# A change to a kernel

A Trainium2 kernel in Tile for eight cores. Each change is traced through the code before it is run; then its result is given, and at the end why.

## The inputs

From the reference program:

~~~python
kernel_name = 'mk_vit_tower_d1_tok_img1024_r4_9b05f6'
~~~

The reference program's inputs, by name, type and shape, before any split over the cores:

~~~text
x: bfloat16 [32, 3, 96, 96]
L0_tok_W: bfloat16 [256, 768]
L0_tok_b: bfloat16 [256]
L0_tok_cls_token: bfloat16 [1, 1, 256]
L0_tok_pos_embedding: bfloat16 [1, 37, 256]
L0_attn_Wq: bfloat16 [256, 256]
L0_attn_bq: bfloat16 [256]
L0_attn_Wk: bfloat16 [256, 256]
L0_attn_bk: bfloat16 [256]
L0_attn_Wv: bfloat16 [256, 256]
L0_attn_bv: bfloat16 [256]
L0_attn_Wo: bfloat16 [256, 256]
L0_attn_bo: bfloat16 [256]
L0_attn_gamma: bfloat16 [256]
L0_attn_beta: bfloat16 [256]
L0_ffn_switch_w: bfloat16 [256, 8]
L0_ffn_switch_b: bfloat16 [8]
L0_ffn_w1: bfloat16 [8, 256, 1024]
L0_ffn_b1: bfloat16 [8, 1024]
L0_ffn_w2: bfloat16 [8, 1024, 256]
L0_ffn_b2: bfloat16 [8, 256]
~~~

## The kernel

This version passes the check below.

~~~python
import contextlib
import numpy as np
from concourse import mybir
import concourse.bass as bass
BF = mybir.dt.bfloat16
F16 = mybir.dt.float16
F32 = mybir.dt.float32
AL = mybir.AluOpType
AF = mybir.ActivationFunctionType
AX = mybir.AxisListType
NEG = -1e30
CAP = 64
def input_shard_spec():
    return {"x": (("core_a", "core_b", "hbm"), None, None, None)}
def _consts():
    import ml_dtypes
    cols = {}
    parts = []
    off = 0
    def add(name, a):
        nonlocal off
        full = np.zeros((128, a.shape[1]), np.float32)
        full[: a.shape[0]] = a
        cols[name] = (off, a.shape[0], a.shape[1])
        parts.append(full)
        off += a.shape[1]
    p = np.arange(128)
    sel = np.zeros((39, 128))
    for c in range(128):
        t = c % 64
        if t < 37:
            sel[t, c] = 1
            sel[37, c] = 1 if t > 0 else 0
            sel[38, c] = 1 if t == 0 else 0
    add("sel", sel)
    t = np.arange(37)
    add("mask", np.where(t[None, :] > t[:, None], NEG, 0.0))
    add("maskT", np.where(t[:, None] > t[None, :], NEG, 0.0))
    add("negI", np.where((p[:, None] % 64) == t[None, :], -1.0, 0.0))
    add("blk", ((p[:, None] // 64) == (p[None, :] // 64)) * ((p[:, None] % 64) < 37) * 1.0)
    add("hmask", ((p[:, None] // 16) == np.arange(8)[None, :]) * 1.0)
    add("iota8", np.tile(np.arange(8)[None, :], (128, 1)))
    add("valid", ((p[:, None] % 64) < 37) * 1.0)
    add("tri", (p[:, None] < p[None, :]) * 1.0)
    add("off8", np.tile(np.arange(8)[None, :] * float(CAP), (128, 1)))
    s = np.arange(2 * CAP)
    ei = np.concatenate([(np.arange(8)[:, None] == (2 * k + s[None, :] // CAP)) * 1.0 for k in range(4)], 1)
    add("eind", ei)
    return np.concatenate(parts, 1).astype(ml_dtypes.bfloat16), cols
def kernel(tc, ins, outs):
    nc = tc.nc
    out = outs[0]
    x = ins["x"]
    carr, cidx = _consts()
    cdram = nc.inline_tensor(carr, name="kconsts")
    NS = 8 * CAP
    with contextlib.ExitStack() as st:
        sb = st.enter_context(tc.sbuf_pool(name="sb", bufs=1))
        ps = st.enter_context(tc.psum_pool(name="ps", bufs=7))
        fps = st.enter_context(tc.psum_pool(name="fps", bufs=1))
        def pst(shape, dt=F32):
            n = int(np.prod(shape[1:]))
            t = ps.tile([128, 2048 // (4 if dt == F32 else 2)], dt, name="bank", tag="bank")
            v = t[:, 0:n]
            if len(shape) == 3:
                v = v.rearrange("p (a b) -> p a b", b=shape[2])
            elif len(shape) == 4:
                v = v.rearrange("p (a b c) -> p a b c", b=shape[2], c=shape[3])
            return v
        xa = sb.tile([72, 1536], BF, name="xa")
        nc.sync.dma_start(out=xa[:], in_=x.rearrange("b c (hp ph) w -> (b c hp) (ph w)", ph=16))
        wsb = sb.tile([128, 2, 768], BF, name="wsb")
        for a in range(2):
            nc.scalar.dma_start(out=wsb[:, a, :], in_=ins["L0_tok_W"][a * 128: a * 128 + 128, :])
        nc.scalar.preload_act_table_set("natural_log_exp_and_others")
        cst = sb.tile([128, carr.shape[1]], BF, name="cst")
        nc.sync.dma_start(out=cst[:], in_=cdram[:, :])
        def C(name):
            o, r, w = cidx[name]
            return cst[0:r, o: o + w]
        identt = sb.tile([128, 128], BF, name="identt")
        nc.gpsimd.memset(identt[:], 1.0)
        nc.gpsimd.affine_select(out=identt[:], in_=identt[:], compare_op=AL.is_equal, fill=0.0,
                                base=0, pattern=[[-1, 128]], channel_multiplier=1)
        ident = identt[:]
        pos = sb.tile([39, 256], BF, name="pos")
        nc.gpsimd.dma_start(out=pos[0:37, :], in_=ins["L0_tok_pos_embedding"][0])
        nc.gpsimd.dma_start(out=pos[37:38, :], in_=ins["L0_tok_b"][:].unsqueeze(0))
        nc.gpsimd.dma_start(out=pos[38:39, :], in_=ins["L0_tok_cls_token"][0])
        wk = sb.tile([128, 2, 256], BF, name="wk")
        wq = sb.tile([128, 2, 256], BF, name="wq")
        wv = sb.tile([128, 2, 256], BF, name="wv")
        wo = sb.tile([128, 2, 256], BF, name="wo")
        for t, n in ((wk, "Wk"), (wq, "Wq"), (wv, "Wv"), (wo, "Wo")):
            nc.sync.dma_start(out=t[:], in_=ins["L0_attn_" + n].rearrange("(a p) k -> p a k", p=128))
        bnat = sb.tile([68, 128], BF, name="bnat")
        nc.gpsimd.dma_start(out=bnat[0:2, :], in_=ins["L0_attn_bq"].rearrange("(a p) -> a p", p=128))
        nc.gpsimd.dma_start(out=bnat[2:4, :], in_=ins["L0_attn_bk"].rearrange("(a p) -> a p", p=128))
        swt = sb.tile([128, 2, 8], BF, name="swt")
        nc.scalar.dma_start(out=swt[:], in_=ins["L0_ffn_switch_w"].rearrange("(a p) k -> p a k", p=128))
        rows = sb.tile([1, 4, 256], BF, name="rows")
        for i, (n, eng) in enumerate((("bv", nc.gpsimd), ("gamma", nc.sync), ("beta", nc.sync), ("bo", nc.gpsimd))):
            eng.dma_start(out=rows[:, i, :], in_=ins["L0_attn_" + n][:].unsqueeze(0))
        nc.sync.dma_start(out=bnat[4:68, :], in_=ins["L0_ffn_b1"].rearrange("e (a p) -> (e a) p", p=128))
        b2 = sb.tile([8, 256], BF, name="b2")
        nc.sync.dma_start(out=b2[:], in_=ins["L0_ffn_b2"][:, :])
        swb = sb.tile([1, 8], BF, name="swb")
        last_small = nc.gpsimd.dma_start(out=swb[:], in_=ins["L0_ffn_switch_b"][:].unsqueeze(0))
        w1 = []
        w2 = []
        nw = 0
        for e in range(8):
            a = sb.tile([128, 2, 1024], BF, name=f"w1_{e}")
            b = sb.tile([128, 8, 256], BF, name=f"w2_{e}")
            for t, s in ((a, ins["L0_ffn_w1"][e].rearrange("(a p) f -> p a f", p=128)),
                         (b, ins["L0_ffn_w2"][e].rearrange("(a p) d -> p a d", p=128))):
                d = nc.sync.dma_start(out=t[:], in_=s)
                nw += 1
                if nw == 1:
                    tc.add_manual_dep(d.ins, last_small.ins.name, mybir.DependencyInfo(
                        mybir.DependencyClass.Sync, mybir.DependencyReason.DATA), reason="bulk weights after the small loads")
            w1.append(a)
            w2.append(b)
        epst = sb.tile([128, 1], F32, name="epst")
        nc.vector.memset(epst[:], 1e-5)
        ones = sb.tile([128, 128], BF, name="ones")
        nc.vector.memset(ones[:], 1.0)
        xT = sb.tile([128, 6, 4, 64], BF, name="xT")
        nc.vector.memset(xT[:].rearrange("p a b c -> p (a b c)").bitcast(mybir.dt.uint32), 0)
        va = sb.tile([128, 2, 16, 17], BF, name="va")
        nc.gpsimd.memset(va[:], 1.0)
        pT = [[sb.tile([128, 296 + 32], BF, name=f"pT{g}{c}") for c in range(2)] for g in range(2)]
        for g in range(2):
            for c in range(2):
                nc.gpsimd.memset(pT[g][c][:, 296:], 1.0)
        qT = sb.tile([128, 2, 4, 64], BF, name="qT")
        nc.gpsimd.memset(qT[:], 0.0)
        iot = sb.tile([128, NS], F16, name="iot")
        ioti = sb.tile([128, NS], mybir.dt.int32, name="ioti")
        nc.gpsimd.iota(ioti[:], pattern=[[1, NS]], base=1, channel_multiplier=0)
        nc.gpsimd.tensor_copy(iot[:], ioti[:])
        validf = sb.tile([128, 1], F32, name="validf")
        nc.gpsimd.tensor_copy(validf[:], C("valid"))
        hmx = sb.tile([128, 8, 74], BF, name="hmx")
        nc.gpsimd.tensor_copy(hmx[:], C("hmask").unsqueeze(2).to_broadcast((128, 8, 74)))
        nIx = sb.tile([128, 37, 8], BF, name="nIx")
        nc.gpsimd.tensor_copy(nIx[:], C("negI").unsqueeze(2).to_broadcast((128, 37, 8)))
        zt = sb.tile([128, 512], BF, name="zt")
        nc.vector.memset(zt[:].bitcast(mybir.dt.uint32), 0)
        fbank = fps.tile([128, 512], F32, name="fbank")
        def fill(n, w=512):
            for _ in range(n):
                nc.tensor.matmul(fbank[:, 0:w], zt[:, 0:128], zt[:, 0:w], start=True, stop=True)
        DVE = mybir.EngineType.DVE
        st.enter_context(tc.manual_schedule(engines={
            mybir.EngineType.PE, mybir.EngineType.DVE, mybir.EngineType.Activation}))
        fill(7)
        xav = xa[:].rearrange("p (h ph wp pw) -> p h ph wp pw", h=2, ph=8, wp=6)
        xap = sb.tile([72, 2, 6, 8, 16], BF, name="xap")
        for h in range(2):
            nc.vector.tensor_copy(xap[:, h], xav[:, h].rearrange("p ph wp pw -> p wp ph pw"))
        xps = []
        for h in range(2):
            p = pst([128, 3, 4, 36])
            pv = p.rearrange("p c b (hp wp) -> p b c hp wp", wp=6)
            for wp in range(6):
                nc.tensor.matmul(pv[:, :, :, :, wp], xap[:, h, wp].rearrange("p a b -> p (a b)"), ident[0:72, 0:72], start=True, stop=True)
            xps.append(p)
        xTv = xT[:].rearrange("p (c h) b t -> p h c b t", h=2)
        nc.scalar.copy(xTv[:, 0, :, :, 1:37], xps[0])
        nc.vector.tensor_copy(xTv[:, 1, :, :, 1:37], xps[1])
        wT = sb.tile([128, 2, 6, 128], BF, name="wT")
        for ec in range(2):
            p = pst([128, 6, 128], BF)
            for k in range(6):
                nc.tensor.transpose(p[:, k, :], wsb[:, ec, k * 128: k * 128 + 128], ident)
            if ec == 0:
                nc.scalar.copy(wT[:, ec], p)
            else:
                nc.vector.tensor_copy(wT[:, ec], p)
        def rstd(mv, name):
            ln = sb.tile([128, 1], F32, name=name + "ln")
            nc.scalar.activation(ln[:], mv[:, 1:2], AF.Ln, bias=epst[:, 0:1])
            rs = sb.tile([128, 1], F32, name=name + "rs")
            nc.scalar.activation(rs[:], ln[:], AF.Exp, scale=-0.5)
            return rs
        def stats(src, name):
            s6 = sb.tile([128, 6], F32, name=name + "s6")
            nc.vector.bn_stats(s6[:], src)
            mv = sb.tile([128, 2], F32, name=name + "mv")
            nc.vector.bn_aggr(mv[:], s6[:])
            return mv, rstd(mv, name)
        hb = sb.tile([128, 2, 256], F32, name="hb")
        hs = [sb.tile([128, 256], F32, name=f"hs{g}") for g in range(2)]
        xnT = sb.tile([128, 2, 256], BF, name="xnT")
        h2 = sb.tile([128, 2, 256], F32, name="h2")
        xn2T = sb.tile([128, 2, 256], BF, name="xn2T")
        xn2 = sb.tile([128, 2, 256], BF, name="xn2")
        onehot = sb.tile([128, 2, 8], BF, name="onehot")
        prob = sb.tile([128, 2], F32, name="prob")
        kb = sb.tile([128, 2, 8, 148], BF, name="kb")
        kT = sb.tile([128, 2, 148], BF, name="kT")
        gb = sb.tile([128, 512], F32, name="gb")
        bcol = sb.tile([128, 68], F32, name="bcol")
        bq4 = sb.tile([128, 2], F32, name="bq4")
        G = [dict(), dict()]
        def embed(g):
            p = pst([128, 256])
            nc.tensor.matmul(p, C("sel"), pos[:], start=True, stop=False)
            for i, k in enumerate((0, 2, 4, 1, 3, 5)):
                nc.tensor.matmul(p, xT[:, k, 2 * g: 2 * g + 2, :].rearrange("p a b -> p (a b)"),
                                 wT[:, :, k, :], start=False, stop=(i == 5))
            G[g]["h"] = p
        def apply1(g):
            mv, rs = G[g]["st"]
            xn = sb.tile([128, 256], BF, name=f"xn{g}")
            nc.vector.tensor_scalar(xn[:], G[g]["h"], mv[:, 0:1], rs[:, 0:1], AL.subtract, AL.mult)
            G[g]["xn"] = xn
        def xt(g, src, dst):
            q = pst([128, 2, 128], BF)
            for c in range(2):
                nc.tensor.transpose(q[:, c, :], src[:, c * 128: c * 128 + 128], ident)
            nc.scalar.copy(dst, q)
        def cmp(k, g):
            return xnT[:, k, g * 128: g * 128 + 128].rearrange("p (i t) -> p i t", t=64)[:, :, 0:37]
        def proj(g, c):
            p = pst([128, 2, 74])
            for i, w in ((0, wk), (1, wq)):
                for k in range(2):
                    nc.tensor.matmul(p[:, i, :], w[:, k, c * 128: c * 128 + 128], cmp(k, g), start=(k == 0), stop=(k == 1))
            G[g]["p", c] = p
        def kqev(g, c):
            p = G[g]["p", c]
            kk = kT[:, c, g * 74: g * 74 + 74]
            nc.vector.tensor_scalar(kk, p[:, 0, :], bcol[:, 2 + c: 3 + c], None, AL.add)
            nc.scalar.activation(qT[:, c, 2 * g: 2 * g + 2, 0:37], p[:, 1, :].rearrange("p (i t) -> p i t", t=37),
                                 AF.Identity, bias=bq4[:, c: c + 1], scale=0.25)
            nc.vector.tensor_tensor(kb[:, c, :, g * 74: g * 74 + 74], kk.unsqueeze(1).to_broadcast((128, 8, 74)), hmx[:], AL.mult)
        def vproj(g):
            p = pst([128, 256])
            for k in range(2):
                nc.tensor.matmul(p, xnT[:, k, g * 128: g * 128 + 128], wv[:, k, :], start=(k == 0), stop=False)
            nc.tensor.matmul(p, ones[0:1, :], rows[:, 0, :], start=False, stop=True)
            nc.scalar.copy(va[:, g, :, 0:16], p.rearrange("p (h d) -> p h d", d=16))
        def scores(g, c):
            S = pst([128, 8, 37])
            nc.tensor.matmul(S, C("sel")[0:37, :], C("mask").unsqueeze(1).to_broadcast((37, 8, 37)), start=True, stop=False)
            for j in range(2):
                i = (2 * g + j) * 37
                nc.tensor.matmul(S[64 * j: 64 * j + 64], qT[:, c, 2 * g + j, :], kb[:, c, :, i: i + 37], start=False, stop=True)
            G[g]["S", c] = S
        def scoresT(g, c):
            T = pst([128, 8, 37])
            nc.tensor.matmul(T, C("sel")[0:37, :], C("maskT").unsqueeze(1).to_broadcast((37, 8, 37)), start=True, stop=False)
            for h in range(8):
                for j in range(2):
                    i = (2 * g + j) * 37
                    nc.tensor.matmul(T[64 * j: 64 * j + 37, h, :], kb[:, c, h, i: i + 37], qT[:, c, 2 * g + j, 0:37], start=False, stop=False)
            G[g]["T", c] = T
        def smax(g, c):
            m = sb.tile([128, 8], BF, name=f"m{g}{c}")
            nc.vector.tensor_reduce(m[:], G[g]["S", c], AX.X, AL.max)
            D = sb.tile([128, 37, 8], BF, name=f"D{g}{c}")
            nc.vector.tensor_tensor(D[:], m[:].unsqueeze(1).to_broadcast((128, 37, 8)), nIx[:], AL.mult)
            G[g]["D", c] = D
        def sexp(g, c):
            T = G[g]["T", c]
            nc.tensor.matmul(T, C("blk"), G[g]["D", c][:].rearrange("p t h -> p h t"), start=False, stop=True)
            nc.scalar.activation(pT[g][c][:, 0:296], T.rearrange("p a b -> p (a b)"), AF.Exp)
        def pv(g, c):
            if c == 0:
                G[g]["O"] = pst([128, 16, 17])
            O = G[g]["O"]
            for h in range(8):
                hh = c * 8 + h
                for j in range(2):
                    nc.tensor.matmul(O[64 * j: 64 * j + 64, hh, :], pT[g][c][64 * j: 64 * j + 37, h * 37: h * 37 + 64],
                                     va[64 * j: 64 * j + 37, g, hh, :], start=True, stop=True)
        def onorm(g):
            O = G[g]["O"]
            ri = sb.tile([128, 16], F32, name=f"ri{g}")
            nc.vector.reciprocal(ri[:], O[:, :, 16])
            on = sb.tile([128, 16, 16], BF, name=f"on{g}")
            nc.vector.tensor_tensor(on[:], O[:, :, 0:16], ri[:].unsqueeze(2).to_broadcast((128, 16, 16)), AL.mult)
            G[g]["on"] = on
        def oproj(g):
            oT = sb.tile([128, 2, 128], BF, name=f"oT{g}")
            xt(g, G[g]["on"][:].rearrange("p a b -> p (a b)"), oT[:])
            G[g]["oT"] = oT
        def wproj(g):
            y = pst([128, 256])
            nc.tensor.matmul(y, ones[0:1, :], rows[:, 3, :], start=True, stop=False)
            for c in range(2):
                nc.tensor.matmul(y, G[g]["oT"][:, c, :], wo[:, c, :], start=False, stop=(c == 1))
            G[g]["y"] = y
        def t1(g):
            mv, rs = G[g]["st2"]
            t = sb.tile([128, 256], F32, name=f"t1{g}")
            nc.vector.scalar_tensor_tensor(t[:], G[g]["y"], mv[:, 0:1], gb[:, 0:256], AL.subtract, AL.mult)
            G[g]["t1"] = t
        def resid(g):
            mv, rs = G[g]["st2"]
            nc.vector.scalar_tensor_tensor(h2[:, g, :], G[g]["t1"][:], rs[:, 0:1], hb[:, g, :], AL.mult, AL.add)
        def apply3(g):
            mv, rs = G[g]["st3"]
            nc.vector.tensor_scalar(xn2[:, g, :], h2[:, g, :], mv[:, 0:1], rs[:, 0:1], AL.subtract, AL.mult)
        def logits(g):
            L = pst([128, 8])
            nc.tensor.matmul(L, ones[0:1, :], swb[:], start=True, stop=False)
            for c in range(2):
                nc.tensor.matmul(L, xn2T[:, c, g * 128: g * 128 + 128], swt[:, c, :], start=False, stop=(c == 1))
            G[g]["L"] = L
        def route(g):
            L = G[g]["L"]
            m8 = sb.tile([128, 8], F32, name=f"m8{g}")
            nc.vector.max(m8[:], L)
            mi = sb.tile([128, 8], mybir.dt.uint32, name=f"mi{g}")
            nc.vector.max_index(mi[:], m8[:], L)
            mif = sb.tile([128, 1], F32, name=f"mif{g}")
            nc.vector.tensor_copy(mif[:], mi[:, 0:1])
            nc.vector.tensor_scalar(onehot[:, g, :], C("iota8"), mif[:, 0:1], validf[:, 0:1], AL.is_equal, AL.mult)
            G[g]["m8"] = m8
        def rprob(g):
            nm = sb.tile([128, 1], F32, name=f"nm{g}")
            nc.vector.tensor_scalar(nm[:], G[g]["m8"][:, 0:1], -1.0, None, AL.mult)
            ex = sb.tile([128, 8], F32, name=f"ex{g}")
            se = sb.tile([128, 1], F32, name=f"se{g}")
            nc.scalar.activation(ex[:], G[g]["L"], AF.Exp, bias=nm[:, 0:1], accum_out=se[:, 0:1])
            G[g]["se"] = se
        embed(0)
        embed(1)
        G[0]["st"] = stats(G[0]["h"], "l10")
        G[1]["st"] = stats(G[1]["h"], "l11")
        p = pst([128, 68], BF)
        nc.tensor.transpose(p, bnat[:, :], ident[0:68, 0:68])
        fill(2)
        apply1(0)
        xt(0, G[0]["xn"], xnT[:, :, 0:128])
        nc.vector.tensor_copy(bcol[:], p)
        nc.vector.tensor_scalar(bq4[:], bcol[:, 0:2], 0.25, None, AL.mult)
        apply1(1)
        proj(0, 0)
        proj(0, 1)
        kqev(0, 0)
        kqev(0, 1)
        xt(1, G[1]["xn"], xnT[:, :, 128:256])
        vproj(0)
        proj(1, 0)
        proj(1, 1)
        scores(0, 0)
        scores(0, 1)
        smax(0, 0)
        scoresT(0, 0)
        smax(0, 1)
        scoresT(0, 1)
        kqev(1, 0)
        sexp(0, 0)
        vproj(1)
        kqev(1, 1)
        sexp(0, 1)
        scores(1, 0)
        pv(0, 0)
        scores(1, 1)
        scoresT(1, 0)
        smax(1, 0)
        pv(0, 1)
        scoresT(1, 1)
        onorm(0)
        sexp(1, 0)
        smax(1, 1)
        oproj(0)
        sexp(1, 1)
        pv(1, 0)
        wproj(0)
        pv(1, 1)
        p = pst([128, 512])
        nc.tensor.matmul(p, ones[0:1, :], rows[:, 1:3, :].rearrange("p a b -> p (a b)"), start=True, stop=True)
        for g in range(2):
            nc.scalar.copy(hs[g][:], G[g]["h"])
        nc.scalar.copy(gb[:], p)
        for g in range(2):
            nc.gpsimd.tensor_tensor(hb[:, g, :], hs[g][:], gb[:, 256:512], AL.add)
        G[0]["st2"] = stats(G[0]["y"], "l20")
        onorm(1)
        oproj(1)
        t1(0)
        wproj(1)
        resid(0)
        G[0]["st3"] = stats(h2[:, 0, :], "l30")
        G[1]["st2"] = stats(G[1]["y"], "l21")
        t1(1)
        apply3(0)
        resid(1)
        xt(0, xn2[:, 0, :], xn2T[:, :, 0:128])
        G[1]["st3"] = stats(h2[:, 1, :], "l31")
        logits(0)
        route(0)
        apply3(1)
        rprob(0)
        xt(1, xn2[:, 1, :], xn2T[:, :, 128:256])
        logits(1)
        route(1)
        rprob(1)
        nc.scalar.preload_act_table_set("gelu_apprx_tanh_and_others")
        R = pst([128, 2, 8])
        nc.tensor.matmul(R[:, 0, :], C("tri"), onehot[:, 0, :], start=True, stop=True)
        nc.tensor.matmul(R[:, 1, :], ones[:], onehot[:, 0, :], start=True, stop=False)
        nc.tensor.matmul(R[:, 1, :], C("tri"), onehot[:, 1, :], start=False, stop=True)
        uu = sb.tile([128, 2, 8], F32, name="uu")
        nc.vector.scalar_tensor_tensor(uu[:], R, float(CAP), onehot[:], AL.is_lt, AL.mult)
        rr = sb.tile([128, 2, 8], F32, name="rr")
        nc.vector.scalar_tensor_tensor(rr[:], R, 1.0, C("off8").unsqueeze(1).to_broadcast((128, 2, 8)), AL.add, AL.add)
        slot = sb.tile([128, 2], F32, name="slot")
        tmp = sb.tile([128, 2, 8], F32, name="tmp")
        nc.vector.tensor_tensor(tmp[:], rr[:], uu[:], AL.mult)
        nc.vector.tensor_reduce(slot[:], tmp[:], AX.X, AL.add)
        Sel = sb.tile([128, 2, NS], BF, name="Sel")
        xsT = sb.tile([128, 2, NS], BF, name="xsT")
        H = NS // 2
        for hf in range(2):
            for g in range(2):
                nc.vector.tensor_scalar(Sel[:, g, hf * H: hf * H + H], iot[:, hf * H: hf * H + H], slot[:, g: g + 1], None, AL.is_equal)
            for k in range(2):
                p = pst([128, H])
                for g in range(2):
                    nc.tensor.matmul(p, xn2[:, g, k * 128: k * 128 + 128], Sel[:, g, hf * H: hf * H + H], start=(g == 0), stop=(g == 1))
                if k == 1:
                    nc.vector.tensor_copy(xsT[:, k, hf * H: hf * H + H], p)
                else:
                    nc.scalar.copy(xsT[:, k, hf * H: hf * H + H], p)
        for g in range(2):
            nc.vector.reciprocal(prob[:, g: g + 1], G[g]["se"][:])
        SelT = sb.tile([128, 4, 2, 128], BF, name="SelT")
        def do_selT():
            p = pst([128, 4, 256], BF)
            for k in range(4):
                for g in range(2):
                    nc.tensor.transpose(p[:, k, g * 128: g * 128 + 128], Sel[:, g, k * 128: k * 128 + 128], ident)
            nc.vector.tensor_copy(SelT[:].rearrange("p a b c -> p a (b c)"), p)
        gp = st.enter_context(tc.sbuf_pool(name="gp", bufs=3))
        Y = [pst([128, 256]) for g in range(2)]
        A = {}
        def layer1(e):
            p = pst([128, 8, CAP])
            for f in range(8):
                for k in range(2):
                    nc.tensor.matmul(p[:, f, :], w1[e][:, k, f * 128: f * 128 + 128], xsT[:, k, e * CAP: e * CAP + CAP],
                                     start=(k == 0), stop=(k == 1))
            z = gp.tile([128, 8, CAP], F32, name="z", tag="z")
            nc.vector.tensor_tensor(z[:], p, bcol[:, 4 + 8 * e: 12 + 8 * e].unsqueeze(2).to_broadcast((128, 8, CAP)), AL.add)
            a = gp.tile([128, 8, CAP], BF, name="a", tag="a", bufs=5)
            nc.scalar.activation(a[:], z[:], AF.Gelu_apprx_tanh)
            A[e] = a
        def layer2(k):
            p = pst([128, 256])
            nc.tensor.matmul(p, C("eind")[:, k * 128: k * 128 + 128], b2[:], start=True, stop=False)
            for f in range(8):
                for j in range(2):
                    nc.tensor.matmul(p[64 * j: 64 * j + 64], A[2 * k + j][:, f, :], w2[2 * k + j][:, f, :], start=False, stop=(f == 7))
            yk = gp.tile([128, 256], BF, name="yk", tag="yk")
            nc.vector.tensor_copy(yk[:], p)
            return yk
        def combine(k, yk):
            for g in range(2):
                nc.tensor.matmul(Y[g], SelT[:, k, g, :], yk[:], start=(k == 0), stop=(k == 3))
        layer1(0)
        layer1(1)
        layer1(2)
        layer1(3)
        y0 = layer2(0)
        do_selT()
        layer1(4)
        y1 = layer2(1)
        layer1(5)
        combine(0, y0)
        combine(1, y1)
        layer1(6)
        y2 = layer2(2)
        layer1(7)
        combine(2, y2)
        y3 = layer2(3)
        combine(3, y3)
        ob = sb.tile([128, 2, 256], BF, name="ob")
        for g in range(2):
            nc.vector.scalar_tensor_tensor(ob[:, g, :], Y[g], prob[:, g: g + 1], h2[:, g, :], AL.mult, AL.add)
        every = sb.tile([128, 8, 2, 256], BF, name="every")
        with tc.collective(replica_groups=[list(range(8))], shared_outs=[every[:]], sems=1) as cc:
            (recv,) = cc.sems
            inc = cc.remote_dma_broadcast_einops(every[:], ob[:], remote_sem=recv, repeat="R p g f -> S p R g f")
            cc.wait_inc(recv, inc, acquire=[every[:]])
        ov = out.rearrange("(r g j) t d -> t j (r g) d", g=2, j=2)
        for j in range(2):
            (nc.sync if j == 0 else nc.scalar).dma_start(out=ov[:, j], in_=every[64 * j: 64 * j + 37].rearrange("p r g d -> p (r g) d"))
~~~

## The check

Each version is built for the chip and then run in the instruction-level simulator with its race detector on. The run must end, and the outputs must be finite and agree with the reference within bounds. A version can fail by a data race, a semaphore race, a deadlock, NaN or inf, wrong values, a read of memory that it has not written, or a refusal by the build. The simulator fills memory that was never written with NaN and refuses most reads of bytes that still belong to an earlier tile. Tile gives a tile its slot at its first write; tiles of one tag take their slots in the order in which the code first writes them, while other ready work may be reordered; a deadlock over slots is found when the kernel is built.

## Change 1, to the kernel above

~~~diff
--- before.py
+++ after.py
@@ -106,15 +106,17 @@
         nc.sync.dma_start(out=b2[:], in_=ins["L0_ffn_b2"][:, :])
         swb = sb.tile([1, 8], BF, name="swb")
         last_small = nc.gpsimd.dma_start(out=swb[:], in_=ins["L0_ffn_switch_b"][:].unsqueeze(0))
+        w1a = sb.tile([128, 8, 2, 1024], BF, name="w1a")
+        w2a = sb.tile([128, 8, 8, 256], BF, name="w2a")
         w1 = []
         w2 = []
         nw = 0
         for e in range(8):
-            a = sb.tile([128, 2, 1024], BF, name=f"w1_{e}")
-            b = sb.tile([128, 8, 256], BF, name=f"w2_{e}")
+            a = w1a[:, e]
+            b = w2a[:, e]
             for t, s in ((a, ins["L0_ffn_w1"][e].rearrange("(a p) f -> p a f", p=128)),
                          (b, ins["L0_ffn_w2"][e].rearrange("(a p) d -> p a d", p=128))):
-                d = nc.sync.dma_start(out=t[:], in_=s)
+                d = nc.sync.dma_start(out=t, in_=s)
                 nw += 1
                 if nw == 1:
                     tc.add_manual_dep(d.ins, last_small.ins.name, mybir.DependencyInfo(
@@ -402,10 +404,13 @@
         route(1)
         rprob(1)
         nc.scalar.preload_act_table_set("gelu_apprx_tanh_and_others")
-        R = pst([128, 2, 8])
+        R = pst([128, 3, 8])
         nc.tensor.matmul(R[:, 0, :], C("tri"), onehot[:, 0, :], start=True, stop=True)
         nc.tensor.matmul(R[:, 1, :], ones[:], onehot[:, 0, :], start=True, stop=False)
         nc.tensor.matmul(R[:, 1, :], C("tri"), onehot[:, 1, :], start=False, stop=True)
+        nc.tensor.matmul(R[:, 2, :], ones[:], onehot[:, 0, :], start=True, stop=False)
+        nc.tensor.matmul(R[:, 2, :], ones[:], onehot[:, 1, :], start=False, stop=True)
+        R, cnt = R[:, 0:2], R[:, 2]
         uu = sb.tile([128, 2, 8], F32, name="uu")
         nc.vector.scalar_tensor_tensor(uu[:], R, float(CAP), onehot[:], AL.is_lt, AL.mult)
         rr = sb.tile([128, 2, 8], F32, name="rr")
@@ -430,6 +435,10 @@
                     nc.scalar.copy(xsT[:, k, hf * H: hf * H + H], p)
         for g in range(2):
             nc.vector.reciprocal(prob[:, g: g + 1], G[g]["se"][:])
+        over = sb.tile([128, 2, 8], F32, name="over")
+        nc.vector.tensor_tensor(over[:], onehot[:], uu[:], AL.subtract)
+        most = sb.tile([128, 1], mybir.dt.int32, name="most")
+        nc.vector.tensor_reduce(most[:], cnt, AX.X, AL.max)
         SelT = sb.tile([128, 4, 2, 128], BF, name="SelT")
         def do_selT():
             p = pst([128, 4, 256], BF)
@@ -463,6 +472,37 @@
         def combine(k, yk):
             for g in range(2):
                 nc.tensor.matmul(Y[g], SelT[:, k, g, :], yk[:], start=(k == 0), stop=(k == 3))
+        def overflow():
+            n_most = nc.values_load(most[0:1, 0:1], min_val=0, max_val=148)
+            with tc.If(n_most > CAP):
+                fz = sb.tile([128, 2, 256], F32, name="fz")
+                nc.vector.memset(fz[:], 0.0)
+                fa = sb.tile([128, 8, 256], BF, name="fa")
+                oT = sb.tile([8, 2, 128], BF, name="ovT")
+                ov16 = sb.tile([128, 2, 8], BF, name="ov16")
+                nc.vector.tensor_copy(ov16[:], over[:])
+                for g in range(2):
+                    p = pst([128, 128], BF)
+                    nc.tensor.transpose(p[0:8], ov16[:, g, :], ident)
+                    nc.vector.tensor_copy(oT[:, g, :], p[0:8])
+                    q = pst([128, 256])
+                    nc.tensor.matmul(q, oT[:, g, :], b2[:], start=True, stop=True)
+                    nc.vector.tensor_copy(fz[:, g, :], q)
+                with tc.For_i(0, 8, 1) as e:
+                    for f in range(8):
+                        p = pst([128, 256])
+                        for k in range(2):
+                            nc.tensor.matmul(p, w1a[:, bass.ds(e, 1), k, f * 128: f * 128 + 128].rearrange("p o f -> p (o f)"),
+                                             xn2T[:, k, :], start=(k == 0), stop=(k == 1))
+                        nc.scalar.activation(fa[:, f, :], p, AF.Gelu_apprx_tanh, bias=bcol[:, bass.ds(4 + 8 * e + f, 1)])
+                    for g in range(2):
+                        q = pst([128, 256])
+                        for f in range(8):
+                            nc.tensor.matmul(q, fa[:, f, g * 128: g * 128 + 128],
+                                             w2a[:, bass.ds(e, 1), f, :].rearrange("p o d -> p (o d)"), start=(f == 0), stop=(f == 7))
+                        nc.vector.scalar_tensor_tensor(fz[:, g, :], q, over[:, g, bass.ds(e, 1)], fz[:, g, :], AL.mult, AL.add)
+                for g in range(2):
+                    nc.vector.scalar_tensor_tensor(h2[:, g, :], fz[:, g, :], prob[:, g: g + 1], h2[:, g, :], AL.mult, AL.add)
         layer1(0)
         layer1(1)
         layer1(2)
@@ -480,6 +520,7 @@
         combine(2, y2)
         y3 = layer2(3)
         combine(3, y3)
+        overflow()
         ob = sb.tile([128, 2, 256], BF, name="ob")
         for g in range(2):
             nc.vector.scalar_tensor_tensor(ob[:, g, :], Y[g], prob[:, g: g + 1], h2[:, g, :], AL.mult, AL.add)
~~~

### Trace

1. The hunks in order, facts only.
 - Hunk 1: the sixteen tiles `w1_e`, `w2_e` become slices of `w1a` [128,8,2,1024] and `w2a` [128,8,8,256]. The DMA target changes from `t[:]` to `t`.
 - Hunk 2: the R view grows to [128,3,8]. Two more matmuls write `R[:, 2, :]`, then R is rebound to `R[:, 0:2]` and `cnt` to `R[:, 2]`.
 - Hunk 3: `over` (F32) and `most` (int32 [128,1]) are written on VectorE.
 - Hunk 4: `overflow()` adds a register load, an If, a nested For_i, tiles `fz`, `fa`, `ovT`, `ov16`, and more tiles of tag "bank".
 - Hunk 5: `overflow()` is called between `combine(3, y3)` and `ob`.

2. Weights. `a = w1a[:, e]` has shape [128,2,1024]. The source `rearrange("(a p) f -> p a f", p=128)` gives the same shape. `w2a[:, e]` is [128,8,256], as is its source. Trip e=0 writes bytes 0..4095 per partition of each tile, e=3 writes 12288..16383 and e=7 writes 28672..32767. No two overlap. Readers use `w1[e][:, k, f * 128: ...]` and `w2[2 * k + j][:, f, :]`, which index the slice as they indexed the tile. Could a reader see bytes not yet loaded? Tile orders accesses from its access history, and each static reader overlaps its own DMA. The dynamic reads lie after every static reader has consumed all eight experts. Every byte therefore has a writer before its read.

3. Space. The weights remain 2 x 32 KiB. The additions are `fz` 2048, `fa` 4096, `ovT` 512, `ov16` 32, `over` 64 and `most` 4 bytes, about 6.6 KiB before padding. The large tiles are weights 64 KiB, `every` 8 KiB, and the rest in pieces of a few KiB. The total is far below the 208 KiB that the Trainium skill gives as usable.

4. The R bank. The view is 24 fp32 columns, 96 bytes, in one 2 KiB bank. The issue order is: group 0 complete, group 1 start then accumulate, group 2 start then accumulate. Does the third start damage group 1? The Trainium skill's PSUM page says `first_mm` clears bits over the whole bank and not data. Group 1 had its last accumulation just before, so no partial sum is open. Group 2's second matmul finds its own bits set and adds. `cnt` is ones^T times both onehots, so each partition holds the full count per expert. The question closes on the printed order of the five matmuls.

5. The life of that bank. `uu` and `rr` read R early, and `cnt` is read only after the Sel loop. In between, four `pst([128, H])` tiles are first written. With 7 slots, R plus four is five, and the L and y readers are already past. The evacuations of the four precede the `cnt` read on VectorE, and none needs R's slot. Then come four layer1 tiles, a layer2 tile and the selT tile, all with readers in written order. No cycle forms.

6. New VectorE work. `over = onehot - uu`: both inputs are in SBUF, start at partition 0 and have shape [128,2,8], so the two-quadrant hazard does not arise. Values are 0 or 1. `most` reduces [128,8] to [128,1] by max into int32. Counts are integers up to 148, exact in fp32. It is a max, not a sum, so nothing accumulates in low precision; `smax` already reduces by max into bf16.

7. The register load. `nc.values_load(most[0:1, 0:1], min_val=0, max_val=148)` reads four bytes that VectorE wrote on all partitions. There are 4 x 37 = 148 valid tokens, so the bound holds. Tile supplies the semaphore. Comparison of a loaded value in `tc.If` is the documented form. How the If combines with `manual_schedule` is not printed; nothing shown forbids it.

8. Body before the loop. The transpose takes `ov16[:, g, :]` [128,8] to `p[0:8]` [8,128] bf16, with input and output dtypes equal. The copy fills `oT[:, g, :]` on 8 partitions. The matmul has K=8, with `oT[:, g, :]` [8,128] and `b2` [8,256], giving [128,256] fp32, 1 KiB. All operands start at partition 0. `ident` and `b2` were written early.

9. Loop, e=0, 3, 7. `w1a[:, bass.ds(e, 1), k, ...]` becomes [128,1,128] and is flattened to [128,128]. `xn2T[:, k, :]` is [128,256] and both halves were written by the two `xt` calls. The bias column is 4+8e+f: 4..11 at e=0, 28..35 at e=3, 60..67 at e=7. `bcol` has 68 columns, so the last is in bounds. `fa[:, f, :]` is 256 bf16, filled for f=0..7 before the second matmuls. `over[:, g, bass.ds(e, 1)]` is [128,1]. The accumulating operation takes q from PSUM and `fz` from SBUF, so only one input is in PSUM. `fz` starts from the memset and the bias copy.

10. Slots in the body. Y[0] and Y[1] stay live until `ob`, leaving five of seven. The last layer2 tile is evacuated by `yk`. Each body tile has one or two matmul writers and a reader directly behind it in the code. Ten tiles per trip pass through five slots without any tile waiting on a later one. Does the bank of Y get rewritten? It is not released, since `ob` reads it later.

11. Values when taken. A dropped token has `uu`=0, so slot 0, while `iot` starts at base=1. It matches nothing and Y is 0. The body adds prob times (w2 output + b2) to h2, and `ob` then adds 0. A kept token has `over`=0, so `fz` is 0 and h2 is unchanged. Padding rows have onehot 0 through `validf`. `prob` is written before the call. Both branch outcomes leave sound numbers.

12. Values when not taken. `fz`, `fa`, `ovT` and `ov16` have no reader outside the If, so nothing unwritten is read afterwards. `h2` keeps its earlier value. The unchanged kernel has no repair for dropped tokens and passes, which suggests that no expert passes 64 here and that the body is usually skipped.

13. The collective. `every` and its semaphore are untouched. `ob` is still written after h2, in order on VectorE, and the remote broadcast waits on `ob`. A core that branches differently only arrives later; the If contains no cross-core operation.

14. Weighing. No data fault, bank clash or slot cycle was found. The riskiest new access is the read of `most` into registers and the branch with dynamic operands under manual ordering. Its data side is closed by `nc.vector.tensor_reduce(most[:], cnt, AX.X, AL.max)` and by index bounds ending at 67. The remaining doubt is a builder refusal of a dynamic scalar pointer or of control flow in that scope, which no printed line shows. The forecast is a pass.

Verdict before the run: it passes the check (chance of passing: 66 in 100).

### Result

The version deadlocked.

~~~text
concourse.bass_interp.DeadlockException: Deadlock detected!
Tile bank_968 (needed by I-961, BassTileConditionalBlock from kernel.py::477) is waiting for a slot of tag 'bank' (without tag= or offset=, a tile's tag is its name) of pool 'ps' (bufs=7); only 2 of that tag's slots are held (by bank_679, bank_680), but this control-flow block can't start until as many are free as its body uses.
If the tiles on a line above must be live at the same time, raise bufs= for their tag or give some of them another tag.
Core 0, ins I-1047, InstTensorScalarPtr from kernel.py::526 deadlocked waiting for instruction I-1044, InstTensorScalarPtr from kernel.py::505 to complete in instruction I-1047
Core 0, ins I-1047, InstTensorScalarPtr from kernel.py::526 deadlocked waiting for instruction I-961, BassTileConditionalBlock from kernel.py::477 to start in instruction I-1047
Core 0, ins I-1048, InstTensorScalarPtr from kernel.py::526 deadlocked waiting for instruction I-1045, InstTensorScalarPtr from kernel.py::505 to complete in instruction I-1048
Core 0, ins I-1048, InstTensorScalarPtr from kernel.py::526 deadlocked waiting for instruction I-1047, InstTensorScalarPtr from kernel.py::526 to start in instruction I-1048
Core 0, ins I-1053, InstRemoteDMABroadcastHostgenTriggerAnt from kernel.py::530 deadlocked waiting for instruction I-1048, InstTensorScalarPtr from kernel.py::526 to complete in instruction I-1053
Core 0, ins I-1053, InstRemoteDMABroadcastHostgenTriggerAnt from kernel.py::530 deadlocked waiting for instruction I-1047, InstTensorScalarPtr from kernel.py::526 to complete in instruction I-1053
Core 0, ins I-1054, InstRemoteWaitInc from kernel.py::531 deadlocked waiting for instruction I-1053, InstRemoteDMABroadcastHostgenTriggerAnt from kernel.py::530 to complete in instruction I-1054
Core 0, ins I-1055, InstDMACopy from kernel.py::534 deadlocked waiting for instruction I-1053, InstRemoteDMABroadcastHostgenTriggerAnt from kernel.py::530 to complete in instruction I-1055
[cut]
~~~

## Trying a fix

The message says `bank_968`, needed by the conditional block I-961 (line 477), waits for a slot, while 2 of the 7 `bank` slots are held, by `bank_679` and `bank_680`. By the code these are `Y[0]` and `Y[1]`: each is open from its first `combine` until `ob` reads it. The new `overflow()` call stands between. Its body calls `pst` 14 times, 4 before the loop and 10 in it, and the block asks for its slots at once. Five are free and do not suffice, so the demand is likely capped at all 7. `ob` (I-1047, I-1048, line 526) waits for the block and for I-1044 and I-1045, the `h2` updates of line 505. That closes the cycle; the message is cut afterwards. A repair must consume `Y` before the block. PSUM has no ninth bank for another tag, as `fbank` holds the eighth. Adding prob times Y into `h2` first frees both slots.

~~~diff
--- before.py
+++ after.py
@@ -521,8 +521,9 @@
         y3 = layer2(3)
         combine(3, y3)
+        for g in range(2):
+            nc.vector.scalar_tensor_tensor(h2[:, g, :], Y[g], prob[:, g: g + 1], h2[:, g, :], AL.mult, AL.add)
         overflow()
         ob = sb.tile([128, 2, 256], BF, name="ob")
-        for g in range(2):
-            nc.vector.scalar_tensor_tensor(ob[:, g, :], Y[g], prob[:, g: g + 1], h2[:, g, :], AL.mult, AL.add)
+        nc.vector.tensor_copy(ob[:], h2[:])
         every = sb.tile([128, 8, 2, 256], BF, name="every")
         with tc.collective(replica_groups=[list(range(8))], shared_outs=[every[:]], sems=1) as cc:
~~~

After the patch no `bank` tile is live across the block, so all 7 slots can be free at its start. The four tiles before the inner loop are each read before it. Without overflow the fp32 sum is the same, rounded once into `ob`; with it, both contributions still add into `h2`. PSUM stays at 8 banks. The risk left is a hidden fault in the dynamic operands or nested control flow, and a block demand above 7. Chance of passing: 77 in 100.

The patched version passed the check.

The run confirms that the block can start once `Y` no longer holds slots; it does not show whether the body was executed, and the patched version was not run on a chip. The patch cures the fault. It gives up the freedom to read `Y` after the block. "A repair must consume `Y` before the block" is false: the number of slots that the body uses is another place to mend, for instance by allocating at most five `pst` tiles in it and reusing them. Seven free slots suffice, so the demand is six or seven.

## Why change 1 failed

A control-flow block in Tile whose body uses only tiles allocated in it starts only when as many slots of a tag are free as those tiles use. The rule comes from the message, and it fits the way Tile schedules everything inside an `If` as a discrete unit. Before the change no block stood between the first `combine` and `ob`, so each later `pst` tile could wait for one slot at a time while `Y` stayed live.

On a chip. The build stops while the instructions are being ordered, so no program exists and nothing reaches a chip.

The trace in hindsight. Step 10 went wrong: "Ten tiles per trip pass through five slots without any tile waiting on a later one." It applied straight-line slot accounting to a control-flow body, assuming without a check that the block could start with five slots free and let its tiles take turns in them. It also left out the four tiles before the loop. Its "one or two matmul writers" is wrong as well: each `q` in the loop is written by eight matmuls, one for each `f`. The printed code gave the cue: `ps` has `bufs=7`, `Y` lives until `ob`, and every `pst` in the body is a new tile of tag "bank". What an `If` needs before it can start was the question to ask.

Step 7 saw that control flow was new but asked only about `manual_schedule`. Step 14 followed it, placing the doubt in a builder refusal and stating that no slot cycle was found. Step 5 puts the evacuations of all four `pst([128, H])` tiles before the `cnt` read on VectorE, but the two with `k == 0` are `nc.scalar.copy` calls, so VectorE's order does not cover them; the failure does not turn on this. The weight and scratch sizes in steps 2 and 3 recount correctly.

To carry over. When a change puts tile allocations inside a Tile `If` or `For_i`, ask how many slots of each tag the whole body uses and compare that with the slots left free by tiles that stay live across the block, rather than assuming that the block can start with fewer free slots than its body uses. The number of tiles is only an upper bound on that: the body here makes 14 `bank` tiles, and the block could start with seven slots free. Where they fall short, consume the live tiles before the block or reuse tiles inside it.
